# A change to a kernel

A Trainium2 kernel in raw Bass. Each change is traced through the code before it is run; then its result is given, and at the end why.

## The kernel

This version passes the check below. Parts that the changes do not touch are left out, as marked.

~~~python
from contextlib import ExitStack
import concourse.bass as bass
from concourse import mybir
F32 = mybir.dt.float32
F32R = mybir.dt.float32r
BF16 = mybir.dt.bfloat16
I32 = mybir.dt.int32
U32 = mybir.dt.uint32
ALU = mybir.AluOpType
ACT = mybir.ActivationFunctionType
AX = mybir.AxisListType
P = 128
# ... lines 13 to 16 left out
        self.N, self.D, self.EDGES, self.E, self.F = n, d, e, experts, f
        self.CH = -(-n // P)
        self.FULL = n // P
        self.REST = n - self.FULL * P
# ... lines 21 to 39 left out
        self.TB = 2 * P
        self.MT = (2 * n + experts * (self.TB - 1)) // self.TB
        self.MT += self.MT % 2
def rows_of(x, s):
    return (x[0:s.FULL * P, :].rearrange("(c p) d -> p c d", p=P), x[s.FULL * P:s.N, :])
def rsqrt(v, link, out, root, value, fix):
    link(v.reciprocal(out, root))
    link(v.tensor_tensor(fix, out, out, ALU.mult))
    link(v.tensor_tensor(fix, fix, value, ALU.mult))
    link(v.tensor_scalar(fix, fix, -0.5, 1.5, ALU.mult, ALU.add))
# ... lines 50 to 55 left out
        def sb(name, shape, dt=F32):
            return ctx.enter_context(nc.sbuf_tensor(name, shape, dt))
        def sem(name):
            return ctx.enter_context(nc.semaphore(name))
        TG, ST, M, CW, CH, B = s.TG, s.STEPS, s.M, s.CW, s.CH, s.BATCH
# ... lines 61 to 78 left out
        ones = sb("ones", [P, P], BF16)
# ... lines 80 to 86 left out
        stats = sb("stats", [P, CH, 6])
        mv = sb("mv", [P, CH, 2])
        std = sb("std", [P, CH])
        fix = sb("fix", [P, CH])
        rstd = sb("rstd", [P, CH])
        shift = sb("shift", [P, CH])
# ... lines 93 to 98 left out
        link_dve = sem("link_dve")
# ... lines 100 to 107 left out
        stats_ready = sem("stats_ready")
        mv_ready = sem("mv_ready")
        std_ready = sem("std_ready")
        rstd_ready = sem("rstd_ready")
        block = ctx.enter_context(nc.Block())
        head = (TG - 1) * P * P
        rows = s.EDGES // P - (TG - 1) * P
        rest = s.EDGES % P
        @block.sync
        def _(sp):
            for dram, tile in ((dst, dst_i), (src, src_i), (ew, val)):
                sp.dma_start(tile[:, 0:TG - 1, :],
                             dram[0:head].rearrange("(g p e) -> p g e", p=P, e=P)).then_inc(edges_in, 16)
            sp.wait_ge(cleared, 3)
            for dram, tile in ((dst, dst_i), (src, src_i), (ew, val)):
                sp.dma_start(tile[0:rows, TG - 1, :],
                             dram[head:head + rows * P].rearrange("(p e) -> p e", e=P)).then_inc(edges_in, 16)
                sp.dma_start(tile[rows:rows + 1, TG - 1, 0:rest],
                             dram[head + rows * P:s.EDGES].rearrange("(p e) -> p e", p=1)).then_inc(edges_in, 16)
            full, tail = rows_of(x, s)
            sp.dma_start(hf[:, 0:s.FULL, :], full).then_inc(x_in, 16)
            sp.wait_ge(cleared, 4)
            sp.dma_start(hf[0:s.REST, s.FULL, :], tail).then_inc(x_in, 16)
# ... lines 131 to 168 left out
            def link(ins):
                count[0] += 1
                ins.then_inc(link_dve, 1)
                dve.wait_ge(link_dve, count[0])
# ... lines 173 to 260 left out
def phase_build(nc, s, tab, a_dram):
    with ExitStack() as ctx:
        def sb(name, shape, dt=F32):
            return ctx.enter_context(nc.sbuf_tensor(name, shape, dt))
        def sem(name):
            return ctx.enter_context(nc.semaphore(name))
# ... lines 267 to 276 left out
        ones = sb("ones_c", [P, P])
        ident = sb("ident_c", [P, P])
# ... lines 279 to 282 left out
        tabs = sem("tabs")
# ... lines 284 to 290 left out
        PARTS = [slice(p, min(p + 32, M)) for p in range(0, M, 32)]
        stored = [sem(f"stored_{n}") for n in range(len(PARTS))]
        block = ctx.enter_context(nc.Block())
        def late(b, first):
            return not isinstance(b, int) or b >= first
        def steps(b):
            return slice(b * B, (b + 1) * B) if isinstance(b, int) else bass.DynSlice(b * B, B)
        def one(b):
            return slice(b, b + 1) if isinstance(b, int) else bass.DynSlice(b, 1)
# ... lines 300 to 327 left out
        def _(pool):
            g = nc.gpsimd
            g.memset(none[:], 0.0).then_inc(tabs, 1)
            g.memset(zeros[:], 0.0).then_inc(tabs, 1)
            g.memset(win[:, :, B * LO:(B + 1) * LO], 0.0).then_inc(tabs, 1)
            g.memset(ones[:], 1.0).then_inc(tabs, 1)
            pool.wait_ge(tabs, 4)
            g.affine_select(out=ident[:], in_=ones[:], pattern=[[1, P]], compare_op=ALU.is_equal,
                            fill=0.0, base=0, channel_multiplier=-1).then_inc(tabs, 1)
# ... lines 337 to 357 left out
            def run(b, i):
                third(b, i % 2)
                if late(b, 1):
                    evacuate(b - 1, (i - 1) % RING)
# ... lines 362 to 382 left out
            def run(b, i):
                u = i % 2
                one_hots(b, u)
                for k in range(3):
                    weigh(b, u, k)
# ... lines 388 to 423 left out
def phase_rounds(nc, s, a_dram, hf, x, x1, moments):
    with ExitStack() as ctx:
        def sb(name, shape, dt=F32):
            return ctx.enter_context(nc.sbuf_tensor(name, shape, dt))
        def sem(name):
            return ctx.enter_context(nc.semaphore(name))
        CH, D, G, PASSES = s.CH, s.D, s.GROUP, s.PASSES
# ... lines 431 to 444 left out
        fix = sb("fix_h", [P, CH])
# ... lines 446 to 457 left out
        link_dve = sem("link_norm")
        scaled = sem("scaled")
# ... lines 460 to 463 left out
        block = ctx.enter_context(nc.Block())
# ... lines 465 to 480 left out
            def load(layer, j):
                w, k = j % SPR // CH, j % CH
                step = layer * SPR + j
                if not isinstance(step, int) or step >= RING:
                    sp.wait_ge(low_split, step - (RING - 1))
                sp.dma_start(a_raw[:, j % RING, :],
                             a_dram.rearrange("i (c n) l -> (i c) (n l)", c=s.CW)[
                                 k * P:(k + 1) * P, w * G * P:(w + 1) * G * P]).then_inc(loaded[j % RING], 16)
# ... lines 489 to 501 left out
        def _(pool):
            nc.gpsimd.memset(x1[:, s.FULL, :], 0.0).then_inc(x1_cleared, 1)
# ... lines 504 to 587 left out
                def link(ins):
                    n[0] += 1
                    ins.then_inc(link_dve, 1)
                    dve.wait_ge(link_dve, layer * (LINKS * PASSES) + n[0])
# ... lines 592 to 683 left out
def phase_route(nc, s, moments, x1, y, gate_w, gate_b, b1, beta, routes, y_dram, x1_dram):
    with ExitStack() as ctx:
        def sb(name, shape, dt=F32):
            return ctx.enter_context(nc.sbuf_tensor(name, shape, dt))
        def sem(name):
            return ctx.enter_context(nc.semaphore(name))
        CH, D, E, MT, F4 = s.CH, s.D, s.E, s.MT, s.F // P
# ... lines 691 to 693 left out
        KD = D // P
        mv = sb("mv_y", [P, CH, 2])
        std = sb("std_y", [P, CH])
        rstd = sb("rstd_y", [P, CH])
        fix = sb("fix_y", [P, CH])
        shift = sb("shift_y", [P, CH])
        ident = sb("ident", [P, P])
# ... lines 701 to 725 left out
        prior = sb("prior", [P, E])
        n_tiles = sb("n_tiles", [P, E])
        tile_end = sb("tile_end", [P, E])
        base = sb("base", [P, E])
# ... lines 730 to 755 left out
        tabs = sem("tabs_y")
        link_dve = sem("link_y")
        beta_added = sem("beta_added")
        y_stored = sem("y_stored")
        mv_ready = sem("mv_y_ready")
        std_ready = sem("std_y_ready")
        shift_ready = sem("shift_ready")
# ... lines 763 to 774 left out
        b1_ready = sem("b1_ready")
# ... lines 776 to 779 left out
        block = ctx.enter_context(nc.Block())
        @block.sync
        def _(sp):
# ... lines 783 to 786 left out
            full, tail = rows_of(y_dram, s)
            G = s.FULL // 4
# ... lines 789 to 794 left out
            full, tail = rows_of(x1_dram, s)
# ... lines 796 to 801 left out
        def _(pool):
# ... lines 803 to 807 left out
            g.affine_select(out=ident[:], in_=all_ones[:, 0:P], pattern=[[1, P]], compare_op=ALU.is_equal,
                            fill=0.0, base=0, channel_multiplier=-1).then_inc(tabs, 1)
            g.affine_select(out=below[:], in_=ones_b[:], pattern=[[1, P]], compare_op=ALU.is_gt,
                            fill=0.0, base=0, channel_multiplier=-1).then_inc(tabs, 1)
# ... lines 812 to 824 left out
        def _(act):
# ... lines 826 to 834 left out
            for c in range(0, CH + AHEAD, 2):
                if c < CH:
                    a.activation(y[:, c, :], x1[:, c, :], ACT.Identity, bias=shift[:, c:c + 1],
                                 scale=rstd[:, c:c + 1]).then_inc(y_even, 1)
# ... lines 839 to 850 left out
        def _(dve):
            v = nc.vector
            n_link = [0]
            def link(ins):
                n_link[0] += 1
                ins.then_inc(link_dve, 1)
                dve.wait_ge(link_dve, n_link[0])
# ... lines 858 to 865 left out
            v.tensor_scalar(mv[:, :, 1], mv[:, :, 1], 1e-5, None, ALU.add).then_inc(mv_ready, 1)
            dve.wait_ge(mv_ready, 1)
            dve.wait_ge(std_ready, 1)
            rsqrt(v, link, rstd[:], std[:], mv[:, :, 1], fix[:])
            link(v.tensor_tensor(rstd[:], rstd[:], fix[:], ALU.mult))
            v.scalar_tensor_tensor(shift[:], mv[:, :, 0], -1.0, rstd[:], ALU.mult, ALU.mult).then_inc(shift_ready, 1)
            dve.wait_ge(shift_ready, 1)
            for c in range(1, CH + AHEAD, 2):
                if c < CH:
                    v.tensor_scalar(y[:, c, :], x1[:, c, :], rstd[:, c:c + 1], shift[:, c:c + 1],
                                    ALU.mult, ALU.add).then_inc(y_odd, 1)
# ... lines 877 to 888 left out
            v.tensor_tensor(gap[:], top[:, :, 1], top[:, :, 0], ALU.subtract).then_inc(gap_ready, 1)
            dve.wait_ge(tabs, 12)
# ... lines 891 to 926 left out
            for k in range(2):
                js = slice(k * CH, (k + 1) * CH)
                v.tensor_tensor(hi_hot[:, :, js], hi_tab[:, :, js], hi_b[:, js].unsqueeze(1).broadcast_to([P, NS, CH]),
                                ALU.is_equal).then_inc(hi_hot_ready, 1)
                v.tensor_tensor(lo_hot[:, :, js], lo_tab[:, :, js], lo_b[:, js].unsqueeze(1).broadcast_to([P, P, CH]),
                                ALU.is_equal).then_inc(split_ready, 1)
                dve.wait_ge(hi_hot_ready, k + 1)
                v.tensor_tensor(hi_no[:, 0, :, js], hi_hot[:, :, js],
                                chunk_no[:, k, :].unsqueeze(1).broadcast_to([P, NS, CH]),
                                ALU.mult).then_inc(split_ready, 1)
# ... lines 937 to 941 left out
            v.tensor_scalar(expert_hot[:], expert_f[:], e_part[:], None, ALU.is_equal).then_inc(hot_ready, 1)
# ... lines 943 to 953 left out
        def _(pe):
            t = nc.tensor
            pe.wait_ge(tabs, 4)
            pe.wait_ge(consts_in, 64)
            def gate(c):
                pe.wait_ge((turned_odd if c % 2 else turned_even), c // 2 + 1)
                for k in range(KD):
                    ins = t.matmul(ps_l[:, c * E:(c + 1) * E], yT[:, c % 4, k, :], gw[:, k, :],
                                   start=(k == 0), stop=(k == KD - 1))
                ins.then_inc(gated, 1)
            for c in range(CH):
# ... lines 965 to 967 left out
                for k in range(KD):
                    ins = t.transpose(ps_y[:, c % 4, k, :], y[:, c, k * P:(k + 1) * P], ident[:, :])
# ... lines 970 to 975 left out
            t.matmul(ps_c[:, 0:E], ones_b[:, :], count_b[:, :], start=True, stop=True)
            t.matmul(ps_c[:, E:2 * E], below[:, :], count_b[:, :], start=True, stop=True).then_inc(counted, 1)
# ... lines 978 to 985 left out
            for f in range(F4):
                ins = t.matmul(ps_b[:, f * MT:(f + 1) * MT], b1_sb[:, f * P:(f + 1) * P], expert_hot[0:E, :],
                               start=True, stop=True)
            ins.then_inc(b1_ready, 1)
class Routes:
    def __init__(self, nc, ctx, s):
        def sb(name, shape, dt=F32):
            return ctx.enter_context(nc.sbuf_tensor(name, shape, dt))
        self.weight = sb("r_weight", [P, 2, s.CH])
        self.token = sb("r_token", [P, s.MT * s.TB // P], U32)
# ... lines 996 to 1375 stand in the diff
            return ctx.enter_context(nc.sbuf_tensor(name, shape, dt))
        self.lo_tab = sb("lo_tab", [P, s.LO, 2], BF16)
        self.key_tab = sb("key_tab", [P, P, 2], BF16)
        self.marks = sb("tab_marks", [P, 5, s.STEPS], BF16)
        self.place = sb("tab_place", [1, s.NB, s.ROW], I32)
        self.base = sb("tab_base", [1, s.NB], I32)
def program(nc, x, src, dst, edge_weight, gate_w, gate_b, w1, b1, w2, b2, gamma, beta, out):
    s = Sizes(x.shape[0], x.shape[1], src.shape[0], gate_w.shape[1], w1.shape[2])
    a_dram = nc.dram_tensor("a_rows", [s.WALL, s.M, s.LO], F32, kind="Internal").ap()
    y_dram = nc.dram_tensor("tokens", [s.N, s.D], F32, kind="Internal").ap()
    x1_dram = nc.dram_tensor("x1_beta", [s.N, s.D], F32, kind="Internal").ap()
    moe_dram = nc.dram_tensor("results", [2 * s.CH * P + s.MT * s.TB, s.D], F32, kind="Internal").ap()
    with ExitStack() as ctx:
        routes = Routes(nc, ctx, s)
        with ExitStack() as nodes:
            x1, hf = [nodes.enter_context(nc.sbuf_tensor(name, [P, s.CH, s.D], F32))
                      for name in ("x1", "hf")]
            moments = nodes.enter_context(nc.sbuf_tensor("moments", [P, s.CH, 6], F32))
            with ExitStack() as stairs:
                tab = Tables(nc, stairs, s)
                phase_tables(nc, s, x, src, dst, edge_weight, hf, tab)
                phase_build(nc, s, tab, a_dram)
# ... lines 1398 to 1405 stand in the diff
    import numpy as np
    import concourse.bacc as bacc
    from concourse.bass_utils import run_bass_kernel_spmd
    nc = bacc.Bacc("TRN2", target_bir_lowering=False, num_devices=1)
    arrays, aps = {}, []
    for name in NAMES:
        a = np.ascontiguousarray(inputs[name])
        arrays["in_" + name] = a
        aps.append(nc.dram_tensor("in_" + name, a.shape, mybir.dt.from_np(a.dtype), kind="ExternalInput").ap())
    out = nc.dram_tensor("out", inputs["x"].shape, F32, kind="ExternalOutput").ap()
    program(nc, *aps, out)
    result = run_bass_kernel_spmd(nc, [arrays], core_ids=[0])
    return result.results[0]["out"]
~~~

## The check

Each version is built for the chip and then run in the instruction-level simulator with its race detector on. The run must end, and the outputs must be finite and agree with the reference within bounds. A version can fail by a data race, a semaphore race, a deadlock, NaN or inf, wrong values, a read of memory that it has not written, or a refusal by the build. The simulator fills memory that was never written with NaN and refuses most reads of bytes that still belong to an earlier tile.

## Change 1, to the kernel above

~~~diff
--- before.py
+++ after.py
@@ -996,380 +996,382 @@
         self.row = sb("r_row", [P, s.MT * s.TB // P], U32)
         self.expert = sb("r_expert", [P, s.MT], I32)
         self.b1 = sb("r_b1", [P, s.MT, s.F // P])
-def phase_experts(nc, s, routes, w1, w2, b2, y_dram, moe_dram):
-    with ExitStack() as ctx:
-        def sb(name, shape, dt=F32):
-            return ctx.enter_context(nc.sbuf_tensor(name, shape, dt))
-        def sem(name):
-            return ctx.enter_context(nc.semaphore(name))
-        D, F, MT, TB = s.D, s.F, s.MT, s.TB
-        KD, KF, HALVES = D // P, F // P, TB // P
-        WN = KD * F
-        w_raw = [sb(f"w{n}_raw", [P, s.E, WN]) for n in (1, 2)]
-        w_high = [sb(f"w{n}_high", [P, 2, WN], F32R) for n in (1, 2)]
-        w_low = [sb(f"w{n}_low", [P, 2, WN], F32R) for n in (1, 2)]
-        b2_t = sb("b2_t", [P, 2, D])
-        x_t = sb("x_t", [P, 2, HALVES, D])
-        x_high = sb("x_high", [P, 2, KD, TB], F32R)
-        x_low = sb("x_low", [P, 2, KD, TB], F32R)
-        b1_t = sb("b1_t", [P, 2, KF])
-        hid = sb("hid", [P, 2, KF, TB])
-        hid_high = sb("hid_high", [P, 2, KF, TB], F32R)
-        hid_low = sb("hid_low", [P, 2, KF, TB], F32R)
-        y_t = sb("y_t", [P, 2, HALVES, D])
-        ones = sb("ones_e", [P, P])
-        ident = sb("ident_e", [P, P])
-        ps_x = ctx.enter_context(nc.psum_tensor("ps_x", [P, 2, KD, TB], F32))
-        ps_h = ctx.enter_context(nc.psum_tensor("ps_h", [P, 2, KF, TB], F32))
-        ps_o = ctx.enter_context(nc.psum_tensor("ps_o", [P, 2, HALVES, D], F32))
-        x_loaded = [sem(f"tokens_in_{u}") for u in range(2)]
-        y_stored = [sem(f"results_out_{u}") for u in range(2)]
-        w_loaded = sem("weights_in")
-        b2_loaded = [sem(f"b2_in_{u}") for u in range(2)]
-        tabs = sem("ident_ready")
-        w_high_ready = [sem(f"w{n}_high_ready") for n in (1, 2)]
-        w_low_ready = [sem(f"w{n}_low_ready") for n in (1, 2)]
-        x_turned = sem("x_turned")
-        x_high_ready = sem("x_high_ready")
-        x_low_ready = sem("x_low_ready")
-        first_done = sem("first_done")
-        b1_ready = sem("b1_t_ready")
-        hid_ready = sem("hid_ready")
-        hid_high_ready = sem("hid_high_ready")
-        hid_low_ready = sem("hid_low_ready")
-        second_done = sem("second_done")
-        y_ready = sem("y_ready")
-        block = ctx.enter_context(nc.Block())
-        def late(t, first):
-            return not isinstance(t, int) or t >= first
-        def one(t):
-            return slice(t, t + 1) if isinstance(t, int) else bass.DynSlice(t, 1)
-        def rows(t):
-            return slice(t * TB, (t + 1) * TB) if isinstance(t, int) else bass.DynSlice(t * TB, TB)
-        def nth(t, u):
-            return (t - u) * 8 + 16
-        def iterations(eng, last, run):
-            for t in range(4):
-                run(t, t % 2)
-            pairs = (last + 1 - 4) // 2
-            with eng.Fori(0, pairs) as j:
-                run(j * 2 + 4, 0)
-                run(j * 2 + 5, 1)
-            for t in range(4 + 2 * pairs, last + 1):
-                run(t, t % 2)
-        def there(t):
-            return not isinstance(t, int) or 0 <= t < MT
-        def experts_of(engine, t, n):
-            at = slice(t, t + n) if isinstance(t, int) else bass.DynSlice(t, n)
-            _, values = nc.values_load_multi_w_load_instructions(
-                routes.expert[0:1, at], engines=[engine], min_val=0, max_val=s.E - 1)
-            return values
-        def of_expert(tile, e):
-            return tile[:, bass.DynSlice(e, 1), :].rearrange("p a n -> p (a n)")
-        @block.sync
-        def _(sp):
-            def load(e):
-                for n, dram in ((0, w1), (1, w2)):
-                    expert = slice(e, e + 1) if isinstance(e, int) else bass.DynSlice(e, 1)
-                    sp.dma_start(w_raw[n][:, expert, :].rearrange("p a (k f) -> p (a k) f", f=dram.shape[2]),
-                                 dram[expert, :, :].rearrange("a (k p) f -> p (a k) f", p=P)).then_inc(w_loaded, 16)
-            load(0)
-            with sp.Fori(1, s.E) as e:
-                sp.wait_ge(w_loaded, e * 32)
-                load(e)
-            sp.wait_ge(w_loaded, s.E * 32)
-        @block.gpsimd
-        def _(pool):
-            g = nc.gpsimd
-            g.memset(ones[:], 1.0).then_inc(tabs, 1)
-            pool.wait_ge(tabs, 1)
-            g.affine_select(out=ident[:], in_=ones[:], pattern=[[1, P]], compare_op=ALU.is_equal,
-                            fill=0.0, base=0, channel_multiplier=-1).then_inc(tabs, 1)
-            def gather(t):
-                if t >= 2:
-                    pool.wait_ge(x_turned, t - 1)
-                for h in range(HALVES):
-                    g.indirect_dma_start(
-                        out=x_t[:, t % 2, h, :], out_offset=None, in_=y_dram,
-                        in_offset=bass.IndirectOffsetOnAxis(
-                            ap=routes.token[:, t * HALVES + h:t * HALVES + h + 1], axis=0),
-                    ).then_inc(x_loaded[t % 2], 16)
-            def scatter(t):
-                pool.wait_ge(y_ready, (t + 1) * HALVES)
-                for h in range(HALVES):
-                    g.indirect_dma_start(
-                        out=moe_dram, out_offset=bass.IndirectOffsetOnAxis(
-                            ap=routes.row[:, t * HALVES + h:t * HALVES + h + 1], axis=0),
-                        in_=y_t[:, t % 2, h, :], in_offset=None,
-                    ).then_inc(y_stored[t % 2], 16)
-            for t in range(MT + 4):
-                if t < MT:
-                    gather(t)
-                if t >= 4:
-                    scatter(t - 4)
-            for u in range(2):
-                pool.wait_ge(y_stored[u], 16 * HALVES * (MT // 2))
-        @block.scalar
-        def _(act):
-            a = nc.scalar
-            def weights(n, t, u, e):
-                act.wait_ge(w_loaded, e * 32 + 32)
-                if late(t, 2):
-                    act.wait_ge((first_done, second_done)[n], t - 1)
-                a.activation(w_high[n][:, u, :], of_expert(w_raw[n], e), ACT.Copy).then_inc(w_high_ready[n], 1)
-            def tokens(t, u):
-                act.wait_ge(x_turned, t + 1)
-                if late(t, 2):
-                    act.wait_ge(first_done, t - 1)
-                a.activation(x_high[:, u, :, :], ps_x[:, u, :, :], ACT.Copy).then_inc(x_high_ready, 1)
-            def hidden(t, u):
-                if late(t, 2):
-                    act.wait_ge(hid_ready, (t - 1) * KF)
-                    act.wait_ge(hid_low_ready, t - 1)
-                a.activation(b1_t[:, u, :], routes.b1[:, one(t), :].rearrange("p a f -> p (a f)"),
-                             ACT.Copy).then_inc(b1_ready, 1)
-                act.wait_ge(b1_ready, t + 1)
-                act.wait_ge(first_done, t + 1)
+def phase_experts(nc, s, ctx, block, routes, w1, w2, b2, y_dram, moe_dram):
+    def sb(name, shape, dt=F32):
+        return ctx.enter_context(nc.sbuf_tensor(name, shape, dt))
+    def sem(name):
+        return ctx.enter_context(nc.semaphore(name))
+    D, F, MT, TB = s.D, s.F, s.MT, s.TB
+    KD, KF, HALVES = D // P, F // P, TB // P
+    WN = KD * F
+    w_high = [sb(f"w{n}_high", [P, 2, WN], F32R) for n in (1, 2)]
+    w_low = [sb(f"w{n}_low", [P, 2, WN], F32R) for n in (1, 2)]
+    b2_t = sb("b2_t", [P, 2, D])
+    x_t = sb("x_t", [P, 2, HALVES, D])
+    x_high = sb("x_high", [P, 2, KD, TB], F32R)
+    x_low = sb("x_low", [P, 2, KD, TB], F32R)
+    b1_t = sb("b1_t", [P, 2, KF])
+    hid = sb("hid", [P, 2, KF, TB])
+    hid_high = sb("hid_high", [P, 2, KF, TB], F32R)
+    hid_low = sb("hid_low", [P, 2, KF, TB], F32R)
+    y_t = sb("y_t", [P, 2, HALVES, D])
+    ones = sb("ones_e", [P, P])
+    ident = sb("ident_e", [P, P])
+    with ExitStack() as raw:
+        w_raw = [raw.enter_context(nc.sbuf_tensor(f"w{n}_raw", [P, s.E, WN], F32)) for n in (1, 2)]
+    ps_x = ctx.enter_context(nc.psum_tensor("ps_x", [P, 2, KD, TB], F32))
+    ps_h = ctx.enter_context(nc.psum_tensor("ps_h", [P, 2, KF, TB], F32))
+    ps_o = ctx.enter_context(nc.psum_tensor("ps_o", [P, 2, HALVES, D], F32))
+    x_loaded = [sem(f"tokens_in_{u}") for u in range(2)]
+    y_stored = [sem(f"results_out_{u}") for u in range(2)]
+    w_loaded = sem("weights_in")
+    b2_loaded = [sem(f"b2_in_{u}") for u in range(2)]
+    tabs = sem("ident_ready")
+    w_high_ready = [sem(f"w{n}_high_ready") for n in (1, 2)]
+    w_low_ready = [sem(f"w{n}_low_ready") for n in (1, 2)]
+    x_turned = sem("x_turned")
+    x_high_ready = sem("x_high_ready")
+    x_low_ready = sem("x_low_ready")
+    first_done = sem("first_done")
+    b1_ready = sem("b1_t_ready")
+    hid_ready = sem("hid_ready")
+    hid_high_ready = sem("hid_high_ready")
+    hid_low_ready = sem("hid_low_ready")
+    second_done = sem("second_done")
+    y_ready = sem("y_ready")
+    def late(t, first):
+        return not isinstance(t, int) or t >= first
+    def one(t):
+        return slice(t, t + 1) if isinstance(t, int) else bass.DynSlice(t, 1)
+    def rows(t):
+        return slice(t * TB, (t + 1) * TB) if isinstance(t, int) else bass.DynSlice(t * TB, TB)
+    def nth(t, u):
+        return (t - u) * 8 + 16
+    def iterations(eng, last, run):
+        for t in range(4):
+            run(t, t % 2)
+        pairs = (last + 1 - 4) // 2
+        with eng.Fori(0, pairs) as j:
+            run(j * 2 + 4, 0)
+            run(j * 2 + 5, 1)
+        for t in range(4 + 2 * pairs, last + 1):
+            run(t, t % 2)
+    def there(t):
+        return not isinstance(t, int) or 0 <= t < MT
+    def experts_of(engine, t, n):
+        at = slice(t, t + n) if isinstance(t, int) else bass.DynSlice(t, n)
+        _, values = nc.values_load_multi_w_load_instructions(
+            routes.expert[0:1, at], engines=[engine], min_val=0, max_val=s.E - 1)
+        return values
+    def of_expert(tile, e):
+        return tile[:, bass.DynSlice(e, 1), :].rearrange("p a n -> p (a n)")
+    @block.sync
+    def _(sp):
+        def load(e):
+            for n, dram in ((0, w1), (1, w2)):
+                expert = slice(e, e + 1) if isinstance(e, int) else bass.DynSlice(e, 1)
+                sp.dma_start(w_raw[n][:, expert, :].rearrange("p a (k f) -> p (a k) f", f=dram.shape[2]),
+                             dram[expert, :, :].rearrange("a (k p) f -> p (a k) f", p=P)).then_inc(w_loaded, 16)
+        load(0)
+        with sp.Fori(1, s.E) as e:
+            sp.wait_ge(w_loaded, e * 32)
+            load(e)
+        sp.wait_ge(w_loaded, s.E * 32)
+    @block.gpsimd
+    def _(pool):
+        g = nc.gpsimd
+        g.memset(ones[:], 1.0).then_inc(tabs, 1)
+        pool.wait_ge(tabs, 1)
+        g.affine_select(out=ident[:], in_=ones[:], pattern=[[1, P]], compare_op=ALU.is_equal,
+                        fill=0.0, base=0, channel_multiplier=-1).then_inc(tabs, 1)
+        def gather(t):
+            if t >= 2:
+                pool.wait_ge(x_turned, t - 1)
+            for h in range(HALVES):
+                g.indirect_dma_start(
+                    out=x_t[:, t % 2, h, :], out_offset=None, in_=y_dram,
+                    in_offset=bass.IndirectOffsetOnAxis(
+                        ap=routes.token[:, t * HALVES + h:t * HALVES + h + 1], axis=0),
+                ).then_inc(x_loaded[t % 2], 16)
+        def scatter(t):
+            pool.wait_ge(y_ready, (t + 1) * HALVES)
+            for h in range(HALVES):
+                g.indirect_dma_start(
+                    out=moe_dram, out_offset=bass.IndirectOffsetOnAxis(
+                        ap=routes.row[:, t * HALVES + h:t * HALVES + h + 1], axis=0),
+                    in_=y_t[:, t % 2, h, :], in_offset=None,
+                ).then_inc(y_stored[t % 2], 16)
+        for t in range(MT + 4):
+            if t < MT:
+                gather(t)
+            if t >= 4:
+                scatter(t - 4)
+        for u in range(2):
+            pool.wait_ge(y_stored[u], 16 * HALVES * (MT // 2))
+    @block.scalar
+    def _(act):
+        a = nc.scalar
+        def weights(n, t, u, e):
+            act.wait_ge(w_loaded, e * 32 + 32)
+            if late(t, 2):
+                act.wait_ge((first_done, second_done)[n], t - 1)
+            a.activation(w_high[n][:, u, :], of_expert(w_raw[n], e), ACT.Copy).then_inc(w_high_ready[n], 1)
+        def tokens(t, u):
+            act.wait_ge(x_turned, t + 1)
+            if late(t, 2):
+                act.wait_ge(first_done, t - 1)
+            a.activation(x_high[:, u, :, :], ps_x[:, u, :, :], ACT.Copy).then_inc(x_high_ready, 1)
+        def hidden(t, u):
+            if late(t, 2):
+                act.wait_ge(hid_ready, (t - 1) * KF)
+                act.wait_ge(hid_low_ready, t - 1)
+            a.activation(b1_t[:, u, :], routes.b1[:, one(t), :].rearrange("p a f -> p (a f)"),
+                         ACT.Copy).then_inc(b1_ready, 1)
+            act.wait_ge(b1_ready, t + 1)
+            act.wait_ge(first_done, t + 1)
+            for f in range(KF):
+                a.activation(hid[:, u, f, :], ps_h[:, u, f, :], ACT.Relu,
+                             bias=b1_t[:, u, f:f + 1]).then_inc(hid_ready, 1)
+        def load_b2(t, u, e):
+            if late(t, 2):
+                act.wait_ge(y_ready, (t - 1) * HALVES)
+            act.dma_start(b2_t[:, u, :], b2[bass.DynSlice(e, 1), :].broadcast_to([P, D])).then_inc(b2_loaded[u], 16)
+        def run(t, u):
+            if there(t):
+                now = experts_of(mybir.EngineType.Activation, t, 2 if there(t + 1) else 1)
+                weights(1, t, u, now[0])
+            if there(t + 1):
+                weights(0, t + 1, 1 - u, now[1])
+                tokens(t + 1, 1 - u)
+            if there(t):
+                hidden(t, u)
+            if there(t):
+                load_b2(t, u, now[0])
+        weights(0, 0, 0, experts_of(mybir.EngineType.Activation, 0, 1)[0])
+        tokens(0, 0)
+        iterations(act, MT - 2, run)
+        run(MT - 1, (MT - 1) % 2)
+    @block.vector
+    def _(dve):
+        v = nc.vector
+        def weights(n, t, u, e):
+            dve.wait_ge(w_high_ready[n], t + 1)
+            v.tensor_tensor(w_low[n][:, u, :], of_expert(w_raw[n], e), w_high[n][:, u, :].bitcast(F32),
+                            ALU.subtract).then_inc(w_low_ready[n], 1)
+        def tokens(t, u):
+            dve.wait_ge(x_high_ready, t + 1)
+            v.tensor_tensor(x_low[:, u, :, :], ps_x[:, u, :, :], x_high[:, u, :, :].bitcast(F32),
+                            ALU.subtract).then_inc(x_low_ready, 1)
+        def hidden(t, u):
+            dve.wait_ge(hid_ready, (t + 1) * KF)
+            if late(t, 2):
+                dve.wait_ge(second_done, t - 1)
+                dve.wait_ge(hid_low_ready, t - 1)
+            v.tensor_copy(hid_high[:, u, :, :], hid[:, u, :, :]).then_inc(hid_high_ready, 1)
+            dve.wait_ge(hid_high_ready, t + 1)
+            v.tensor_tensor(hid_low[:, u, :, :], hid[:, u, :, :], hid_high[:, u, :, :].bitcast(F32),
+                            ALU.subtract).then_inc(hid_low_ready, 1)
+        def result(t, u):
+            dve.wait_ge(b2_loaded[u], nth(t, u))
+            dve.wait_ge(second_done, t + 1)
+            if late(t, 2):
+                dve.wait_ge(y_stored[u], (nth(t, u) - 16) * HALVES)
+            for h in range(HALVES):
+                v.tensor_tensor(y_t[:, u, h, :], ps_o[:, u, h, :], b2_t[:, u, :], ALU.add).then_inc(y_ready, 1)
+        def run(t, u):
+            if there(t):
+                now = experts_of(mybir.EngineType.DVE, t, 2 if there(t + 1) else 1)
+                weights(1, t, u, now[0])
+            if there(t + 1):
+                weights(0, t + 1, 1 - u, now[1])
+                tokens(t + 1, 1 - u)
+            if there(t):
+                hidden(t, u)
+            if there(t - 1):
+                result(t - 1, 1 - u)
+        weights(0, 0, 0, experts_of(mybir.EngineType.DVE, 0, 1)[0])
+        tokens(0, 0)
+        iterations(dve, MT - 2, run)
+        for t in (MT - 1, MT):
+            run(t, t % 2)
+    @block.tensor
+    def _(pe):
+        mm = nc.tensor.matmul
+        def turn(t, u):
+            pe.wait_ge(x_loaded[u], nth(t, u) * HALVES)
+            if late(t, 2):
+                pe.wait_ge(x_low_ready, t - 1)
+            for h in range(HALVES):
+                for k in range(KD):
+                    ins = nc.tensor.transpose(ps_x[:, u, k, h * P:(h + 1) * P], x_t[:, u, h, k * P:(k + 1) * P],
+                                              ident[:, :])
+            ins.then_inc(x_turned, 1)
+        def first(t, u):
+            pe.wait_ge(x_low_ready, t + 1)
+            pe.wait_ge(w_low_ready[0], t + 1)
+            if late(t, 2):
+                pe.wait_ge(hid_ready, (t - 1) * KF)
+            for f in range(KF):
+                n = 0
+                for k in range(KD):
+                    at = slice(k * F + f * P, k * F + (f + 1) * P)
+                    for w, x in ((w_high, x_high), (w_high, x_low), (w_low, x_high)):
+                        ins = mm(ps_h[:, u, f, :], w[0][:, u, at], x[:, u, k, :],
+                                 start=(n == 0), stop=(n == 3 * KD - 1))
+                        n += 1
+            ins.then_inc(first_done, 1)
+        def second(t, u):
+            pe.wait_ge(hid_low_ready, t + 1)
+            pe.wait_ge(w_low_ready[1], t + 1)
+            if late(t, 2):
+                pe.wait_ge(y_ready, (t - 1) * HALVES)
+            for half in range(HALVES):
+                n = 0
+                tokens = slice(half * P, (half + 1) * P)
                 for f in range(KF):
-                    a.activation(hid[:, u, f, :], ps_h[:, u, f, :], ACT.Relu,
-                                 bias=b1_t[:, u, f:f + 1]).then_inc(hid_ready, 1)
-            def load_b2(t, u, e):
-                if late(t, 2):
-                    act.wait_ge(y_ready, (t - 1) * HALVES)
-                act.dma_start(b2_t[:, u, :], b2[bass.DynSlice(e, 1), :].broadcast_to([P, D])).then_inc(b2_loaded[u], 16)
-            def run(t, u):
-                if there(t):
-                    now = experts_of(mybir.EngineType.Activation, t, 2 if there(t + 1) else 1)
-                    weights(1, t, u, now[0])
-                if there(t + 1):
-                    weights(0, t + 1, 1 - u, now[1])
-                    tokens(t + 1, 1 - u)
-                if there(t):
-                    hidden(t, u)
-                if there(t):
-                    load_b2(t, u, now[0])
-            weights(0, 0, 0, experts_of(mybir.EngineType.Activation, 0, 1)[0])
-            tokens(0, 0)
-            iterations(act, MT - 2, run)
-            run(MT - 1, (MT - 1) % 2)
-        @block.vector
-        def _(dve):
-            v = nc.vector
-            def weights(n, t, u, e):
-                dve.wait_ge(w_high_ready[n], t + 1)
-                v.tensor_tensor(w_low[n][:, u, :], of_expert(w_raw[n], e), w_high[n][:, u, :].bitcast(F32),
-                                ALU.subtract).then_inc(w_low_ready[n], 1)
-            def tokens(t, u):
-                dve.wait_ge(x_high_ready, t + 1)
-                v.tensor_tensor(x_low[:, u, :, :], ps_x[:, u, :, :], x_high[:, u, :, :].bitcast(F32),
-                                ALU.subtract).then_inc(x_low_ready, 1)
-            def hidden(t, u):
-                dve.wait_ge(hid_ready, (t + 1) * KF)
-                if late(t, 2):
-                    dve.wait_ge(second_done, t - 1)
-                    dve.wait_ge(hid_low_ready, t - 1)
-                v.tensor_copy(hid_high[:, u, :, :], hid[:, u, :, :]).then_inc(hid_high_ready, 1)
-                dve.wait_ge(hid_high_ready, t + 1)
-                v.tensor_tensor(hid_low[:, u, :, :], hid[:, u, :, :], hid_high[:, u, :, :].bitcast(F32),
-                                ALU.subtract).then_inc(hid_low_ready, 1)
-            def result(t, u):
-                dve.wait_ge(b2_loaded[u], nth(t, u))
-                dve.wait_ge(second_done, t + 1)
-                if late(t, 2):
-                    dve.wait_ge(y_stored[u], (nth(t, u) - 16) * HALVES)
-                for h in range(HALVES):
-                    v.tensor_tensor(y_t[:, u, h, :], ps_o[:, u, h, :], b2_t[:, u, :], ALU.add).then_inc(y_ready, 1)
-            def run(t, u):
-                if there(t):
-                    now = experts_of(mybir.EngineType.DVE, t, 2 if there(t + 1) else 1)
-                    weights(1, t, u, now[0])
-                if there(t + 1):
-                    weights(0, t + 1, 1 - u, now[1])
-                    tokens(t + 1, 1 - u)
-                if there(t):
-                    hidden(t, u)
-                if there(t - 1):
-                    result(t - 1, 1 - u)
-            weights(0, 0, 0, experts_of(mybir.EngineType.DVE, 0, 1)[0])
-            tokens(0, 0)
-            iterations(dve, MT - 2, run)
-            for t in (MT - 1, MT):
-                run(t, t % 2)
-        @block.tensor
-        def _(pe):
-            mm = nc.tensor.matmul
-            def turn(t, u):
-                pe.wait_ge(x_loaded[u], nth(t, u) * HALVES)
-                if late(t, 2):
-                    pe.wait_ge(x_low_ready, t - 1)
-                for h in range(HALVES):
-                    for k in range(KD):
-                        ins = nc.tensor.transpose(ps_x[:, u, k, h * P:(h + 1) * P], x_t[:, u, h, k * P:(k + 1) * P],
-                                                  ident[:, :])
-                ins.then_inc(x_turned, 1)
-            def first(t, u):
-                pe.wait_ge(x_low_ready, t + 1)
-                pe.wait_ge(w_low_ready[0], t + 1)
-                if late(t, 2):
-                    pe.wait_ge(hid_ready, (t - 1) * KF)
-                for f in range(KF):
-                    n = 0
-                    for k in range(KD):
-                        at = slice(k * F + f * P, k * F + (f + 1) * P)
-                        for w, x in ((w_high, x_high), (w_high, x_low), (w_low, x_high)):
-                            ins = mm(ps_h[:, u, f, :], w[0][:, u, at], x[:, u, k, :],
-                                     start=(n == 0), stop=(n == 3 * KD - 1))
-                            n += 1
-                ins.then_inc(first_done, 1)
-            def second(t, u):
-                pe.wait_ge(hid_low_ready, t + 1)
-                pe.wait_ge(w_low_ready[1], t + 1)
-                if late(t, 2):
-                    pe.wait_ge(y_ready, (t - 1) * HALVES)
-                for half in range(HALVES):
-                    n = 0
-                    tokens = slice(half * P, (half + 1) * P)
-                    for f in range(KF):
-                        at = slice(f * D, (f + 1) * D)
-                        for h, w in ((hid_high, w_high), (hid_high, w_low), (hid_low, w_high)):
-                            ins = mm(ps_o[:, u, half, :], h[:, u, f, tokens], w[1][:, u, at],
-                                     start=(n == 0), stop=(n == 3 * KF - 1))
-                            n += 1
-                ins.then_inc(second_done, 1)
-            def run(t, u):
-                if there(t + 1):
-                    turn(t + 1, 1 - u)
-                if there(t):
-                    first(t, u)
-                if there(t - 1):
-                    second(t - 1, 1 - u)
-            pe.wait_ge(tabs, 2)
-            turn(0, 0)
-            iterations(pe, MT - 2, run)
-            for t in (MT - 1, MT):
-                run(t, t % 2)
-def phase_combine(nc, s, routes, gamma, x1_dram, y_dram, moe_dram, out):
-    with ExitStack() as ctx:
-        def sb(name, shape, dt=F32):
-            return ctx.enter_context(nc.sbuf_tensor(name, shape, dt))
-        def sem(name):
-            return ctx.enter_context(nc.semaphore(name))
-        CH, D = s.CH, s.D
-        cuts = [0, 2, 6, 11, 16, 20, 23, CH]
-        GROUPS = [range(a, b) for a, b in zip(cuts, cuts[1:])]
-        NG = len(GROUPS)
-        y = sb("y_again", [P, CH, D])
-        x1 = sb("x1_again", [P, CH, D])
-        found = sb("found", [P, CH, 2, D])
-        gm = sb("gm", [P, D])
-        stats = sb("stats_z", [P, CH, 6])
-        mv = sb("mv_z", [P, CH, 2])
-        std = sb("std_z", [P, CH])
-        rstd = sb("rstd_z", [P, CH])
-        fix = sb("fix_z", [P, CH])
-        shift = sb("shift_z", [P, CH])
-        gm_in = sem("gm_in")
-        y_in = [sem(f"y_again_in_{g}") for g in range(NG)]
-        x1_in = [sem(f"x1_again_in_{g}") for g in range(NG)]
-        found_in = [[sem(f"found_{g}_{k}") for k in range(2)] for g in range(NG)]
-        mixed = sem("mixed")
-        stats_ready = sem("stats_z_ready")
-        mv_ready = sem("mv_z_ready")
-        std_ready = sem("std_z_ready")
-        link_dve = sem("link_z")
-        shift_ready = sem("shift_z_ready")
-        normalised = sem("normalised")
-        scaled = sem("scaled_z")
-        done = sem("rows_done")
-        stored = sem("rows_stored")
-        block = ctx.enter_context(nc.Block())
-        def rows(c):
-            return P if c < s.FULL else s.REST
-        @block.sync
-        def _(sp):
-            sp.dma_start(gm[:, :], gamma.rearrange("(a e) -> a e", a=1).broadcast_to([P, D])).then_inc(gm_in, 16)
-            def load(dram, tile, into, g):
-                full, tail = rows_of(dram, s)
-                cs = slice(GROUPS[g].start, min(GROUPS[g].stop, s.FULL))
-                sp.dma_start(tile[:, cs, :], full[:, cs, :]).then_inc(into, 16)
-                if g == NG - 1:
-                    sp.dma_start(tile[0:s.REST, s.FULL, :], tail).then_inc(into, 16)
-            for g in range(NG):
-                load(y_dram, y, y_in[g], g)
-                for k in range(2):
-                    load(moe_dram[k * CH * P:k * CH * P + s.N, :], found[:, :, k, :], found_in[g][k], g)
-                if g:
-                    load(x1_dram, x1, x1_in[g - 1], g - 1)
-            load(x1_dram, x1, x1_in[NG - 1], NG - 1)
-            for c in range(CH):
-                sp.wait_ge(done, c + 1)
-                sp.dma_start(out[c * P:c * P + rows(c), :], y[0:rows(c), c, :]).then_inc(stored, 16)
-            sp.wait_ge(stored, 16 * CH)
-        @block.scalar
-        def _(act):
-            def normalise(g):
-                act.wait_ge(shift_ready, g + 1)
-                for c in GROUPS[g]:
+                    at = slice(f * D, (f + 1) * D)
+                    for h, w in ((hid_high, w_high), (hid_high, w_low), (hid_low, w_high)):
+                        ins = mm(ps_o[:, u, half, :], h[:, u, f, tokens], w[1][:, u, at],
+                                 start=(n == 0), stop=(n == 3 * KF - 1))
+                        n += 1
+            ins.then_inc(second_done, 1)
+        def run(t, u):
+            if there(t + 1):
+                turn(t + 1, 1 - u)
+            if there(t):
+                first(t, u)
+            if there(t - 1):
+                second(t - 1, 1 - u)
+        pe.wait_ge(tabs, 2)
+        turn(0, 0)
+        iterations(pe, MT - 2, run)
+        for t in (MT - 1, MT):
+            run(t, t % 2)
+    return w_low_ready, y_stored
+def phase_combine(nc, s, ctx, block, routes, gamma, x1_dram, y_dram, moe_dram, out, w_low_ready, y_stored):
+    def sb(name, shape, dt=F32):
+        return ctx.enter_context(nc.sbuf_tensor(name, shape, dt))
+    def sem(name):
+        return ctx.enter_context(nc.semaphore(name))
+    CH, D = s.CH, s.D
+    cuts = [0, 2, 6, 11, 16, 20, 23, CH]
+    GROUPS = [range(a, b) for a, b in zip(cuts, cuts[1:])]
+    NG = len(GROUPS)
+    y = sb("y_again", [P, CH, D])
+    x1 = sb("x1_again", [P, CH, D])
+    found = sb("found", [P, CH, 2, D])
+    gm = sb("gm", [P, D])
+    stats = sb("stats_z", [P, CH, 6])
+    mv = sb("mv_z", [P, CH, 2])
+    std = sb("std_z", [P, CH])
+    rstd = sb("rstd_z", [P, CH])
+    fix = sb("fix_z", [P, CH])
+    shift = sb("shift_z", [P, CH])
+    gm_in = sem("gm_in")
+    y_in = [sem(f"y_again_in_{g}") for g in range(NG)]
+    x1_in = [sem(f"x1_again_in_{g}") for g in range(NG)]
+    found_in = [[sem(f"found_{g}_{k}") for k in range(2)] for g in range(NG)]
+    mixed = sem("mixed")
+    stats_ready = sem("stats_z_ready")
+    mv_ready = sem("mv_z_ready")
+    std_ready = sem("std_z_ready")
+    link_dve = sem("link_z")
+    shift_ready = sem("shift_z_ready")
+    normalised = sem("normalised")
+    scaled = sem("scaled_z")
+    done = sem("rows_done")
+    stored = sem("rows_stored")
+    def rows(c):
+        return P if c < s.FULL else s.REST
+    @block.sync
+    def _(sp):
+        sp.dma_start(gm[:, :], gamma.rearrange("(a e) -> a e", a=1).broadcast_to([P, D])).then_inc(gm_in, 16)
+        def load(dram, tile, into, g):
+            full, tail = rows_of(dram, s)
+            cs = slice(GROUPS[g].start, min(GROUPS[g].stop, s.FULL))
+            sp.dma_start(tile[:, cs, :], full[:, cs, :]).then_inc(into, 16)
+            if g == NG - 1:
+                sp.dma_start(tile[0:s.REST, s.FULL, :], tail).then_inc(into, 16)
+        sp.wait_ge(w_low_ready[0], s.MT)
+        for g in range(NG):
+            load(y_dram, y, y_in[g], g)
+        for g in range(NG):
+            load(x1_dram, x1, x1_in[g], g)
+        sp.wait_ge(w_low_ready[1], s.MT)
+        for done_u in y_stored:
+            sp.wait_ge(done_u, s.MT // 2 * 16 * (s.TB // P))
+        for g in range(NG):
+            for k in range(2):
+                load(moe_dram[k * CH * P:k * CH * P + s.N, :], found[:, :, k, :], found_in[g][k], g)
+        for c in range(CH):
+            sp.wait_ge(done, c + 1)
+            sp.dma_start(out[c * P:c * P + rows(c), :], y[0:rows(c), c, :]).then_inc(stored, 16)
+        sp.wait_ge(stored, 16 * CH)
+    @block.scalar
+    def _(act):
+        def normalise(g):
+            act.wait_ge(shift_ready, g + 1)
+            for c in GROUPS[g]:
+                n = rows(c)
+                nc.scalar.activation(y[0:n, c, :], y[0:n, c, :], ACT.Identity, bias=shift[0:n, c:c + 1],
+                                     scale=rstd[0:n, c:c + 1]).then_inc(normalised, 1)
+        for g in range(NG):
+            act.wait_ge(mv_ready, g + 2)
+            r = slice(GROUPS[g].start, GROUPS[g].stop)
+            nc.scalar.activation(std[:, r], mv[:, r, 1], ACT.Sqrt).then_inc(std_ready, 1)
+            normalise(g)
+    @block.vector
+    def _(dve):
+        v = nc.vector
+        n_link = [0]
+        def link(ins):
+            n_link[0] += 1
+            ins.then_inc(link_dve, 1)
+            dve.wait_ge(link_dve, n_link[0])
+        v.memset(mv[:], 1.0).then_inc(mv_ready, 1)
+        dve.wait_ge(mv_ready, 1)
+        dve.wait_ge(gm_in, 16)
+        def finish(g):
+            dve.wait_ge(x1_in[g], 16 + 16 * (g == NG - 1))
+            for c in GROUPS[g]:
+                n = rows(c)
+                dve.wait_ge(normalised, c + 1)
+                v.tensor_tensor(y[0:n, c, :], y[0:n, c, :], gm[0:n, :], ALU.mult).then_inc(scaled, 1)
+            for c in GROUPS[g]:
+                n = rows(c)
+                dve.wait_ge(scaled, c + 1)
+                v.tensor_tensor(y[0:n, c, :], y[0:n, c, :], x1[0:n, c, :], ALU.add).then_inc(done, 1)
+        n_mixed = 0
+        for g in range(NG):
+            cs, G = GROUPS[g], len(GROUPS[g])
+            r = slice(cs.start, cs.stop)
+            dve.wait_ge(y_in[g], 16 + 16 * (g == NG - 1))
+            for k in range(2):
+                dve.wait_ge(found_in[g][k], 16 + 16 * (g == NG - 1))
+                for c in cs:
                     n = rows(c)
-                    nc.scalar.activation(y[0:n, c, :], y[0:n, c, :], ACT.Identity, bias=shift[0:n, c:c + 1],
-                                         scale=rstd[0:n, c:c + 1]).then_inc(normalised, 1)
-            for g in range(NG):
-                act.wait_ge(mv_ready, g + 2)
-                r = slice(GROUPS[g].start, GROUPS[g].stop)
-                nc.scalar.activation(std[:, r], mv[:, r, 1], ACT.Sqrt).then_inc(std_ready, 1)
-                normalise(g)
-        @block.vector
-        def _(dve):
-            v = nc.vector
-            n_link = [0]
-            def link(ins):
-                n_link[0] += 1
-                ins.then_inc(link_dve, 1)
-                dve.wait_ge(link_dve, n_link[0])
-            v.memset(mv[:], 1.0).then_inc(mv_ready, 1)
-            dve.wait_ge(mv_ready, 1)
-            dve.wait_ge(gm_in, 16)
-            def finish(g):
-                dve.wait_ge(x1_in[g], 16 + 16 * (g == NG - 1))
-                for c in GROUPS[g]:
-                    n = rows(c)
-                    dve.wait_ge(normalised, c + 1)
-                    v.tensor_tensor(y[0:n, c, :], y[0:n, c, :], gm[0:n, :], ALU.mult).then_inc(scaled, 1)
-                for c in GROUPS[g]:
-                    n = rows(c)
-                    dve.wait_ge(scaled, c + 1)
-                    v.tensor_tensor(y[0:n, c, :], y[0:n, c, :], x1[0:n, c, :], ALU.add).then_inc(done, 1)
-            n_mixed = 0
-            for g in range(NG):
-                cs, G = GROUPS[g], len(GROUPS[g])
-                r = slice(cs.start, cs.stop)
-                dve.wait_ge(y_in[g], 16 + 16 * (g == NG - 1))
-                for k in range(2):
-                    dve.wait_ge(found_in[g][k], 16 + 16 * (g == NG - 1))
-                    for c in cs:
-                        n = rows(c)
-                        if k:
-                            dve.wait_ge(mixed, n_mixed - G + 1)
-                        v.scalar_tensor_tensor(y[0:n, c, :], found[0:n, c, k, :], routes.weight[0:n, k, c:c + 1],
-                                               y[0:n, c, :], ALU.mult, ALU.add).then_inc(mixed, 1)
-                        n_mixed += 1
-                for c in cs:
-                    dve.wait_ge(mixed, n_mixed - G + (c - cs.start) + 1)
-                    v.bn_stats(stats[0:rows(c), c, :], y[0:rows(c), c, :]).then_inc(stats_ready, 1)
-                for c in cs:
-                    dve.wait_ge(stats_ready, c + 1)
-                    ins = v.bn_aggr(mv[0:rows(c), c, :], stats[0:rows(c), c, :])
-                link(ins)
-                v.tensor_scalar(mv[:, r, 1], mv[:, r, 1], 1e-5, None, ALU.add).then_inc(mv_ready, 1)
-                dve.wait_ge(mv_ready, g + 2)
-                dve.wait_ge(std_ready, g + 1)
-                rsqrt(v, link, rstd[:, r], std[:, r], mv[:, r, 1], fix[:, r])
-                link(v.tensor_tensor(rstd[:, r], rstd[:, r], fix[:, r], ALU.mult))
-                v.scalar_tensor_tensor(shift[:, r], mv[:, r, 0], -1.0, rstd[:, r],
-                                       ALU.mult, ALU.mult).then_inc(shift_ready, 1)
-                if g:
-                    finish(g - 1)
-            finish(NG - 1)
+                    if k:
+                        dve.wait_ge(mixed, n_mixed - G + 1)
+                    v.scalar_tensor_tensor(y[0:n, c, :], found[0:n, c, k, :], routes.weight[0:n, k, c:c + 1],
+                                           y[0:n, c, :], ALU.mult, ALU.add).then_inc(mixed, 1)
+                    n_mixed += 1
+            for c in cs:
+                dve.wait_ge(mixed, n_mixed - G + (c - cs.start) + 1)
+                v.bn_stats(stats[0:rows(c), c, :], y[0:rows(c), c, :]).then_inc(stats_ready, 1)
+            for c in cs:
+                dve.wait_ge(stats_ready, c + 1)
+                ins = v.bn_aggr(mv[0:rows(c), c, :], stats[0:rows(c), c, :])
+            link(ins)
+            v.tensor_scalar(mv[:, r, 1], mv[:, r, 1], 1e-5, None, ALU.add).then_inc(mv_ready, 1)
+            dve.wait_ge(mv_ready, g + 2)
+            dve.wait_ge(std_ready, g + 1)
+            rsqrt(v, link, rstd[:, r], std[:, r], mv[:, r, 1], fix[:, r])
+            link(v.tensor_tensor(rstd[:, r], rstd[:, r], fix[:, r], ALU.mult))
+            v.scalar_tensor_tensor(shift[:, r], mv[:, r, 0], -1.0, rstd[:, r],
+                                   ALU.mult, ALU.mult).then_inc(shift_ready, 1)
+            if g:
+                finish(g - 1)
+        finish(NG - 1)
 class Tables:
     def __init__(self, nc, ctx, s):
         def sb(name, shape, dt=F32):
@@ -1398,8 +1400,9 @@
             phase_rounds(nc, s, a_dram, hf, x, x1, moments)
             y = hf
             phase_route(nc, s, moments, x1, y, gate_w, gate_b, b1, beta, routes, y_dram, x1_dram)
-        phase_experts(nc, s, routes, w1, w2, b2, y_dram, moe_dram)
-        phase_combine(nc, s, routes, gamma, x1_dram, y_dram, moe_dram, out)
+        with ExitStack() as tail, nc.Block() as block:
+            w_low_ready, y_stored = phase_experts(nc, s, tail, block, routes, w1, w2, b2, y_dram, moe_dram)
+            phase_combine(nc, s, tail, block, routes, gamma, x1_dram, y_dram, moe_dram, out, w_low_ready, y_stored)
 NAMES = ["x", "src", "dst", "edge_weight", "L0_ffn_gate_w", "L0_ffn_gate_b", "L0_ffn_w1", "L0_ffn_b1",
          "L0_ffn_w2", "L0_ffn_b2", "L0_ffn_gamma", "L0_ffn_beta"]
 def kernel(**inputs):
~~~

### Trace

1. The diff, hunk by hunk.
- Hunk 1, `phase_experts`: takes `ctx` and `block` from the caller. `w_raw` moves to the end of the SBUF allocations, inside `with ExitStack() as raw:`, which closes at once. The engine bodies are only dedented. It returns `w_low_ready, y_stored`.
- Hunk 1, `phase_combine`: shares `ctx` and `block`. The sync queue loads `gm`, waits `w_low_ready[0] >= MT`, loads all `y` and all `x1`, waits `w_low_ready[1] >= MT` and both `y_stored`, then loads `found`. The scalar and vector bodies are only dedented.
- Hunk 2, `program`: both phases run in one `nc.Block()` with one stack `tail`. The block boundary between them is gone, and with it whatever ordering it gave.

2. Layout. The expert tensors from `w_high` to `ident_e` stay live in `tail`. `w1_raw` then `w2_raw` are allocated last and released. The next SBUF allocations are those of combine, in order: `y`, `x1`, `found`, `gm`, `stats`, `mv`, `std`, `rstd`, `fix`, `shift`. They can land on the released bytes. Let W = E·KD·F·4 bytes per raw tensor and U = CH·D·4. With placement from the freed base, `y` spans [0, U), `x1` [U, 2U), `found` [2U, 4U), and `gm` starts at 4U. `w1_raw` spans [0, W) and `w2_raw` [W, 2W). D, E and F come from the inputs and are not printed; `cuts` gives only CH ≥ 24.

3. Use of `w_raw` after its release. The handles are used in `sp.dma_start(w_raw[n][:, expert, :]...)` and `of_expert(w_raw[n], e)` after the context has closed. The Trainium skill does not say whether the builder refuses this, so a refusal stays possible but does not follow from a printed line.

4. Who reads `w_raw`, and is the last read covered? Scalar `weights(n, t, ...)` reads it and increments `w_high_ready[n]`. Vector `weights` waits `w_high_ready[n] >= t + 1`, reads it and increments `w_low_ready[n]`. For n = 0: one prologue call, then `run(t)` for t = 0..MT−2 handles t+1, which gives MT increments. For n = 1: `run(t)` for t = 0..MT−1 gives MT. So `w_low_ready[n] >= MT` follows the last read of `w_raw[n]` on both engines. Both waits are reachable and have a single producer.

5. `y` and `x1` loads. They wait only on `w_low_ready[0] >= MT`, which frees `w1_raw`. At that point vector has done `weights(0, MT−1)` inside `run(MT−2)`, while `weights(1, MT−1)` in `run(MT−1)` still has to read `w2_raw`. The loads are ordered only if 2U ≤ W. As an illustration with assumed sizes D = 256, F = 512, E = 8 and CH = 24: W = 8·1024·4 = 32768 and U = 24576, so 2U = 49152 > W, and `x1` would reach into `w2_raw`. With other sizes it fits. The printed lines do not settle this.

6. `found` loads. They follow `w_low_ready[1] >= MT`, so both raw tensors are free. They read `moe_dram`, written by the scatters. Each `y_stored[u]` receives MT/2 tiles × HALVES × 16; MT is even by `self.MT += self.MT % 2`. The wait `s.MT // 2 * 16 * (s.TB // P)` equals that full total and matches the pool's own `16 * HALVES * (MT // 2)`. A full total cannot be met early, so the DRAM read is ordered.

7. `gm` load. It is the first new instruction on the sync queue, ahead of `sp.wait_ge(w_low_ready[0], s.MT)`. Its only predecessor is `sp.wait_ge(w_loaded, s.E * 32)`, which orders it after the weight writes but not after their reads. If 4U < 2W, `gm` lies inside `w2_raw`; the DMA then overwrites weight bytes that scalar and vector read for the expert stored there, with nothing ordering the two. If 4U ≥ 2W, `gm` is on fresh bytes.

8. Steps 5 and 7 together. Step 5 is safe only when 2U ≤ W, that is 4U ≤ 2W. Step 7 is safe only when 4U ≥ 2W. Both hold only when 2U = W exactly, which needs 2·CH·D = E·KD·F, that is 256·CH = E·F. For CH = 24 this needs E·F = 6144 (12 × 512 meets it, 8 × 512 does not); for CH = 32 it needs 8192 (8 × 1024 or 16 × 512). The `cuts` steps of 3 to 5 suggest CH between 24 and 27, so the equality is possible but narrow. In every other case one of the two writes lands in `w2_raw` while its readers are unordered. The split of waits by n shows that the placement over the raw tensors is intended, and without reuse the live set would be both phases together, which threatens space instead.

9. How the overlap surfaces. If 2U > W, the `x1` DMA writes `w2_raw` bytes after `w_low_ready[0] >= MT`. Scalar reads of `w2_raw` up to tile MT−2 precede that count through `w_high_ready[1]` and vector order, while `weights(1, MT−1)` on both engines is unordered and reads only the slice of one expert. Whether that slice overlaps depends on the routing. If it overlaps, the access is a race, or a read of bytes now written under another name. If 2U < W, `gm` sits in the upper part of `w2_raw`, in the slice of a late expert, and the write has typically landed before that expert's tile is read. The read then finds bytes of `gm` with no ordering edge; the unordered pair is a race on every schedule, provided a tile uses that expert.

10. Vector start of combine. `v.memset(mv[:], 1.0)` follows `result(MT−1)` on the vector queue. `mv` may lie in `w2_raw`. `result(MT−1)` waits `second_done >= MT`, and `second(MT−1)` waited `w_low_ready[1] >= MT`, so all raw reads are complete. Writes to `stats`, `std`, `rstd`, `fix` and `shift` come later still, behind `found_in` and `mv_ready`.

11. Deadlock and semaphores. The sync queue's new waits depend on vector and pool work that needs only `w_loaded` from sync, issued earlier. Vector's combine waits come after its expert work. Scalar's `mv_ready` wait follows its last `load_b2`. No cycle forms. New semaphores live at once: 1 + 7 + 7 + 14 + 10 = 39, on top of 22 from the experts, below the 256 on the core, of which some are reserved (Trainium skill, "Trainium Kernel Development and Optimization"). Each `y_in[g]`, `x1_in[g]` and `found_in[g][k]` is waited at its full count. `y_dram` and `x1_dram` were stored in an earlier block.

12. Weighing. Counts, `moe_dram` ordering and progress close. The open fault is the reuse of the raw weight bytes: either the unguarded `gm` load or the `x1` load behind only `w_low_ready[0]` overlaps `w2_raw`, unless 2U equals W. The expected first failure is an unordered DMA write against a weight read. A stale-owner read or a refusal at build ranks below it, and a pass needs the exact size match or a routing that avoids the overlapped slice.

Verdict before the run: it fails with a data race (chance of passing: 30 in 100).

### Result

The version failed with a data race.

~~~text
RaceCondition: Single-core race (core 0)
READ(w2_raw) without proper synchronization with prior op WRITE(gm) that updates gm_in to 16, but this READ only waited on gm_in >= 0. The prior op is SDMA packets on HWDGE queue of SP (qSPDynamicHW) engines 0,1,2,3,4,5,6,7,8,9,10,11,12,13,14,15 (#736 on engine 0).
Prior Instruction I-14080 :  SP DMACopy out=[dt.float32@gm_set:[[256, 128], [1, 256]]] in=[dt.float32@in_L0_ffn_gamma_set:[[0, 128], [1, 256]]] queue=qSPDynamicHW mode=Copy oob_is_err=True cce_op=AluOpType.bypass single_packet=False ant_dge_precooked=True  update:S[gm_in]+=16
Current Instruction I-12995 : ACT Activation out=[dt.float32r@w2_high_set+1024:[[2048, 128], [1, 1024]]] in=[dt.float32@w2_raw_set:R[Activation_tmp_12993][[16384, 128], [1, 1024]], 0, 1, 0] func=ActivationFunctionType.Copy  update:S[w2_high_ready]++1
~~~

## Trying a fix

Step 7 found this: I-14080 writes `gm` while I-12995, scalar's copy into `w2_high`, reads `w2_raw`. The message's 256, 1024 and 16384 give D, WN and E·WN. The load must follow `w_low_ready[1] >= MT`, which covers both engines' last reads.

~~~diff
--- before.py
+++ after.py
@@ -1286,5 +1286,4 @@
     @block.sync
     def _(sp):
-        sp.dma_start(gm[:, :], gamma.rearrange("(a e) -> a e", a=1).broadcast_to([P, D])).then_inc(gm_in, 16)
         def load(dram, tile, into, g):
             full, tail = rows_of(dram, s)
@@ -1299,4 +1298,5 @@
             load(x1_dram, x1, x1_in[g], g)
         sp.wait_ge(w_low_ready[1], s.MT)
+        sp.dma_start(gm[:, :], gamma.rearrange("(a e) -> a e", a=1).broadcast_to([P, D])).then_inc(gm_in, 16)
         for done_u in y_stored:
             sp.wait_ge(done_u, s.MT // 2 * 16 * (s.TB // P))
~~~

The `gm` write now follows every `w2_raw` read. Since `gm` lay inside `w2_raw`, 4U < 2W, so `y` and `x1` fit in `w1_raw` and their wait suffices. Vector waits `gm_in` only after its last `w_low_ready[1]` increment, so no cycle forms. Counts and space are unchanged. The remaining risk is a second race that this one hid, from the merged block; a pass is likely. Chance of passing: 87 in 100.

The patched version passed the check.

The pass confirms the moved `gm` load and a race-free merged block in the simulator; the patched version was not run on a chip. The patch cures the fault, and lets that load overlap only the end of the expert phase, after the last read of `w2_raw`. Another place to mend is the layout: `gm` allocated before `raw` would keep the early load, for more space (not run). The forecast's fit of `y` and `x1` in `w1_raw` assumes the unprinted placement.

## Why change 1 failed

The rule: a write into released bytes must be ordered after every earlier read and write of them. A wait on the loads of the old tensor orders the write after its writes alone; a wait that follows the last read is needed too, here on the count that the last reader raises.

Before the change, this load stood in a separate `nc.Block()` after the expert phase, and that boundary kept the two apart.

A chip could be harmed too (not run): the Trainium skill, "Trainium Architecture — The Big Picture", states that engines synchronize only through semaphores, so gamma could replace 1024 bytes per partition of one expert's `w2` weights before they are read.

The trace in hindsight. Step 7 named the reported pair, and step 9 followed it to the race. Step 7 is false in "If 4U < 2W, `gm` lies inside `w2_raw`": that holds only once 4U reaches W, as the message implies here; below that `gm` would lie in `w1_raw`. Steps 8, 9 and 12 repeat the slip where they place the write in `w2_raw`. Here W = 65536 and U = CH·1024, so equality needs CH = 32, and the `gm` overlap needs CH ≤ 31. Step 8's formula, "Both hold only when 2U = W exactly", stands. Step 5's second fault is absent: 2U < W, and the patched version keeps those `x1` loads. Step 3's refusal did not occur. Steps 2, 5, 7 and 8 rested on unprinted sizes and assumed placement. Step 8's "steps of 3 to 5" also misses the first step of `cuts`, which is 2.

To carry over. When new tiles reuse the bytes of a released tensor inside one block, as after merging two phases, list the first writes to each part of each new tile, small constants included, and check that each is ordered, directly or through other waits, after the last read and the last write of the old bytes.
